# A change to a kernel

A Trainium2 kernel in raw Bass. Each change is traced through the code before it is run; then its result is given, and at the end why.

## The inputs

From the reference program:

~~~python
kernel_name = 'mk_hybrid_d1_jaxref_r4_37da21'
~~~

The reference program's inputs, by name, type and shape:

~~~text
L0_attn_a_x: float32 [2, 2048, 256]
L0_attn_a_Wqkv: float32 [256, 192]
L0_attn_a_Wout: float32 [64, 256]
L0_attn_a_bout: float32 [256]
L0_attn_b_Wq: float32 [256, 256]
L0_attn_b_bq: float32 [256]
L0_attn_b_Wk: float32 [256, 256]
L0_attn_b_bk: float32 [256]
L0_attn_b_Wv: float32 [256, 256]
L0_attn_b_bv: float32 [256]
L0_attn_b_Wo: float32 [256, 256]
L0_attn_b_bo: float32 [256]
L0_ffn_ln_gamma: float32 [256]
L0_ffn_ln_beta: float32 [256]
L0_ffn_abel_w: float32 [256, 256]
L0_ffn_abel_b: float32 [256]
L0_ffn_moe_gate_w: float32 [256, 8]
L0_ffn_moe_gate_b: float32 [8]
L0_ffn_ew1: float32 [8, 256, 512]
L0_ffn_eb1: float32 [8, 512]
L0_ffn_ew2: float32 [8, 512, 256]
L0_ffn_eb2: float32 [8, 256]
L0_ffn_gens: float32 [3, 256, 256]
L0_ffn_gc_w: float32 [512, 1]
L0_ffn_gc_b: float32 [1]
~~~

## The kernel

This version passes the check below. Parts that the changes do not touch are left out, as marked.

~~~python
from contextlib import ExitStack
import concourse.bass as bass
from concourse import mybir
F32, F32R, BF16, I32 = mybir.dt.float32, mybir.dt.float32r, mybir.dt.bfloat16, mybir.dt.int32
ACT, ALU, AX = mybir.ActivationFunctionType, mybir.AluOpType, mybir.AxisListType
P = 128
EPS = 1e-5
BANK = 512
LOWEST = -3.0e38
def build(nc, d, out):
    B, N, C = d["L0_attn_a_x"].shape
    HD = d["L0_attn_a_Wout"].shape[0]
    E, _, H = d["L0_ffn_ew1"].shape
# ... lines 14 to 16 left out
    T = B * N
    NT = T // P
    BT = N // P
    KC = C // P
# ... lines 21 to 31 stand in the diff
        def sb(name, shape, dt=F32):
            return ctx.enter_context(nc.sbuf_tensor(name, shape, dt))
        taken = []
        def sem(name):
            taken.append(nc.alloc_semaphore(name))
            return taken[-1]
        def release(first):
            nc.clear_and_free_semaphores(taken[first:])
            del taken[first:]
            nc.all_engine_barrier()
        def under(name, shape, dt):
            with nc.sbuf_tensor(name, shape, dt) as t:
                return t
# ... lines 45 to 51 stand in the diff
        ab = sb("ab", [P, NT, C])
        ew1 = sb("ew1", [P, KC, E, H])
        queries = under("queries", [P, 2, KC, N], F32)
        ew2 = sb("ew2", [P, HC, E, C])
        abw = sb("abw", [P, KC, C + E])
        gcw = sb("gcw", [P, 2, C])
        gcb = sb("gcb", [P, 1])
        eb1p = sb("eb1p", [2 * QROW + E, H], BF16)
        eb2p = sb("eb2p", [2 * QROW + E, C], BF16)
        abbp = sb("abbp", [2 * QROW + 1, C + E], BF16)
        vbp = sb("vbp", [2 * QROW + 1, C], BF16)
        sel = sb("sel", [2 * QROW + E, E, P], BF16)
# ... lines 64 to 66 left out
        gam = sb("gam", [P, KC])
        ident = sb("ident", [P, P])
        identb = sb("identb", [P, P], BF16)
        causal = sb("causal", [P, P], BF16)
        tri = sb("tri", [P, P], BF16)
        onesb = sb("onesb", [P, P], BF16)
        onesf = sb("onesf", [1, P])
# ... lines 74 to 80 stand in the diff
        ctxm = sb("ctxm", [HD + 1, B, C])
        wout = sb("wout", [HD, C])
        hmask = sb("hmask", [HD, HD])
# ... lines 84 to 90 stand in the diff
        high2 = nc.dram_tensor("high2", (E, P, HC * C), F32).ap()
        xs_out = nc.dram_tensor("residual", (NG, P, GT * C), F32).ap()
        ab_out = nc.dram_tensor("dense", (NG, P, GT * C), F32).ap()
        x_in = sem("x_in")
        class Arena:
            def __init__(self, flat):
                self.flat, self.at = flat, 0
            def take(self, *shape, dt=F32, rows=P):
                n = 1
                for s in shape:
                    n *= s
                w = n if dt in (F32, I32) else (n + 1) // 2
                v = self.flat[0:rows, self.at:self.at + w]
                self.at += w
                assert self.at <= self.flat.shape[1], self.at
                if dt != F32:
                    v = v.bitcast(dt)
                if len(shape) == 2:
                    v = v.rearrange("p (a b) -> p a b", a=shape[0])
                if len(shape) == 3:
                    v = v.rearrange("p (a b c) -> p a b c", a=shape[0], b=shape[1])
                return v
        def flat(t):
            return t[:].rearrange("p a b -> p (a b)")
        wqkv = flat(ab)[:, NT * C - KC * 3 * HD:].rearrange("p (c n) -> p c n", c=KC)
        R = flat(xh)[:, 0:KC * C].rearrange("p (c j) -> p c j", c=KC)
        def cols(view, bc):
            return view.unsqueeze(len(view.shape)).to_broadcast(list(view.shape) + [bc])
        def f32r(view):
            return view.bitcast(F32R)
        def psum(b, n=1):
            return bank[:, b:b + n, :].rearrange("p a b -> p (a b)")
        def copy(eng, o, i, scale=1.0):
            return eng.activation(o, i, ACT.Copy, scale=scale)
        def weights():
# ... lines 126 to 133 left out
            a2 = Arena(w)
# ... lines 135 to 143 left out
            row = a2.take(2, C, rows=1)
            frow = a2.take(C + E, rows=1)
            rem = a2.take(H, rows=E)
            rem2 = a2.take(C, rows=E)
            p2 = a2.take(H, rows=E, dt=BF16)
            gsum = a2.take(NROT * KC)
            gmx, gall = a2.take(1), a2.take(1)
            thr = a2.take(24)
            cmp = a2.take(24)
            sf, scf, scale = a2.take(1), a2.take(1), a2.take(1)
# ... lines 154 to 163 stand in the diff
            g_mx, g_all, A_ok, AT_ps, AT_ok = sem("g_mx"), sem("g_all"), sem("A_ok"), sem("AT_ps"), sem("AT_ok")
            horner_ps, X_ok, s_ok = sem("horner_ps"), sem("X_ok"), sem("s_ok")
            A2_ps, A2_ok, A3_ps, A3_ok, A3T_ps, A3T_ok = (sem("A2_ps"), sem("A2_ok"), sem("A3_ps"), sem("A3_ok"),
                                                          sem("A3T_ps"), sem("A3T_ok"))
            poly_ok, b_ok = sem("poly_ok"), sem("b_ok")
            sq_T, ET_ok, sq_Y = sem("sq_T"), sem("ET_ok"), sem("sq_Y")
            rot_T, rot_TS, rot_Y, rot_ok = sem("rot_T"), sem("rot_TS"), sem("rot_Y"), sem("rot_ok")
            eb2_T, eb2_TS, eb2_Y = sem("eb2_T"), sem("eb2_TS"), sem("eb2_Y")
            at_ps, at_ok, vb_ok = sem("at_ps"), sem("at_ok"), sem("vb_ok")
# ... lines 173 to 177 left out
            with nc.Block() as block:
                @block.sync
                def _(sp):
# ... lines 181 to 194 left out
                    for h in range(2):
                        sp.dma_start(gcw[:, h, :], d["L0_ffn_gc_w"][(1 - h) * C:(2 - h) * C, :].rearrange("n o -> (o n)")
                                     .partition_broadcast(P)).then_inc(w_small, 16)
                    sp.dma_start(gcb[:], d["L0_ffn_gc_b"].partition_broadcast(P)).then_inc(w_small, 16)
                    sp.wait_ge(w_gens, 16)
                    for c in range(KC):
                        sp.dma_start(ew1[:, c, :, :], d["L0_ffn_ew1"][:, c * P:(c + 1) * P, :].rearrange("e p h -> p e h")
                                     ).then_inc(w_ew, 16)
# ... lines 203 to 211 stand in the diff
                    def then(ins):
                        nonlocal n
                        n += 1
                        ins.then_inc(order, 1)
                        pool.wait_ge(order, n)
                    def select(t, pattern, base, cm, op, fill):
                        return pool.affine_select(out=t, in_=t, compare_op=op, fill=fill, base=base, pattern=pattern,
                                                  channel_multiplier=cm)
# ... lines 220 to 226 stand in the diff
                    then(pool.memset(ident[:], 0.0))
                    select(ident[:], [[-1, P]], 0, 1, ALU.not_equal, 1.0).then_inc(consts, 1)
                    then(pool.memset(eye, 0.0))
                    select(eye, [[P, KC], [-1, C]], 0, 1, ALU.not_equal, 1.0).then_inc(consts, 1)
                    then(pool.memset(identb[:], 0.0))
                    select(identb[:], [[-1, P]], 0, 1, ALU.not_equal, 1.0).then_inc(consts, 1)
                    then(pool.memset(zero[:], 0.0))
                    pool.memset(zero[:, C + 1:], -1.0).then_inc(zero_ok, 1)
                    then(pool.memset(tri[:], 1.0))
                    select(tri[:], [[1, P]], 0, -1, ALU.is_gt, 0.0).then_inc(consts, 1)
# ... lines 237 to 251 left out
                    pool.partition_all_reduce(gall, gmx, P, bass.bass_isa.ReduceOp.max).then_inc(g_all, 1)
                @block.vector
                def _(v):
                    n = 0
                    def then(ins):
                        nonlocal n
                        n += 1
                        ins.then_inc(dve, 1)
                        v.wait_ge(dve, n)
                    def parts(o, src, width, rows):
# ... lines 262 to 268 left out
                    v.wait_ge(iotas, 7)
# ... lines 270 to 462 left out
        def after(eng, semaphore, value):
            if not isinstance(value, int) or value >= 1:
                eng.wait_ge(semaphore, value)
        class Norm:
            def __init__(self, name, arena, ring=2):
# ... lines 468 to 474 left out
                self.stats_ok, self.sums_ok = sem(name + "_stats"), sem(name + "_sums")
                self.var_ok, self.arg_ok, self.root_ok = sem(name + "_var"), sem(name + "_arg"), sem(name + "_root")
            def statistics(self, v, n, tiles):
# ... lines 478 to 483 left out
                v.tensor_tensor(dif, st[:, :, 1], st[:, :, 4], ALU.subtract).then_inc(self.sums_ok, 1)
                v.tensor_tensor(m2, st[:, :, 2], st[:, :, 5], ALU.add).then_inc(self.sums_ok, 1)
                v.wait_ge(self.sums_ok, 3 * (n + 1))
                v.scalar_tensor_tensor(dif, dif, 0.25, dif, ALU.mult, ALU.mult).then_inc(self.var_ok, 1)
                v.wait_ge(self.var_ok, 2 * n + 1)
                v.scalar_tensor_tensor(var, m2, 1.0 / C, dif, ALU.mult, ALU.add).then_inc(self.var_ok, 1)
                v.wait_ge(self.var_ok, 2 * n + 2)
                v.tensor_scalar(self.arg[u][:, 0, :], var, EPS, None, ALU.add).then_inc(self.arg_ok, 1)
                v.tensor_scalar(self.arg[u][:, 1, :], var, 1.0 + EPS, EPS * EPS, ALU.mult, ALU.add).then_inc(self.arg_ok, 1)
            def roots(self, pool, n, many=1):
                u = n % self.ring
                at = slice(u * 2 * GT, (u + many) * 2 * GT)
                pool.wait_ge(self.arg_ok, 2 * (n + many))
                pool.tensor_tensor(self.roots_[:, at], self.args[:, at], mhalf[:, 0:1].to_broadcast([P, many * 2 * GT]), ALU.pow).then_inc(self.root_ok, 1)
        qT = work[0:HD + 1, 0:T]
        route = Arena(work[:, WORK - ROUTE:WORK])
        zab = route.take(NT)
# ... lines 501 to 507 stand in the diff
        tails = route.take(E, dt=I32)
        def context():
            a = Arena(flat(ab))
            ln = [a.take(GT, C) for _ in range(2)]
            lnT = [a.take(KC, BANK) for _ in range(2)]
# ... lines 513 to 518 left out
            nb_ok, ln_ok, lnT_ps, lnT_ok = sem("a_nb"), sem("a_ln"), sem("a_lnT_ps"), sem("a_lnT")
            kvq_ps, vq_ok, kmax_ok, ksh_ok = sem("a_kvq_ps"), sem("a_vq"), sem("a_kmax"), sem("a_kshift")
            kexp_ok, ksum_ok, k_ok, ctx_ps = sem("a_kexp"), sem("a_ksum"), sem("a_k"), sem("a_ctx_ps")
            cm_ok, m_ps, ones_ok, m_ok = sem("a_cm"), sem("a_m_ps"), sem("a_ones"), sem("a_m")
# ... lines 523 to 526 left out
            fold_T, fold_TS, fold_Y, fold_ok = sem("fold_T"), sem("fold_TS"), sem("fold_Y"), sem("fold_ok")
# ... lines 528 to 530 left out
            high1_ok, rest1_ok, ew1_ok, rest2_ok = sem("high1"), sem("rest1"), sem("ew1"), sem("rest2")
            st_high = sem("high2_stored")
            st1 = [sem(f"low1_stored{k}") for k in range(2)]
            st2 = [sem(f"low2_stored{k}") for k in range(4)]
# ... lines 535 to 537 left out
            with nc.Block() as block:
                @block.sync
                def _(sp):
                    for n in range(2 * E):
# ... lines 542 to 548 left out
                        if n % 2:
                            sp.dma_start(high2[n // 2].rearrange("p (h c) -> p h c", h=HC), ew2[:, :, n // 2, :]).then_inc(st_high, 16)
# ... lines 551 to 556 left out
                def _(pool):
                    pool.memset(work[HD:HD + 1, 0:T], 1.0).then_inc(ones_ok, 1)
# ... lines 559 to 716 left out
        def mixture(r):
# ... lines 718 to 725 left out
            mine = a.take(2, GT, E)
            eq, cand = mine[:, 0], mine[:, 1]
            cnt = [a.take(GT, E, dt=BF16) for _ in range(2)]
# ... lines 729 to 751 stand in the diff
            if r == 0:
                att_ps, x1_ok = s("att_ps"), s("x1")
            nb_ok, xh_ok, res_ok = s("nb"), s("xh"), s("res")
            xT_ps, xT_ok, ab_ps, gelu_ok, lg_ok = s("xT_ps"), s("xT"), s("dense_ps"), s("gelu"), s("logits")
            dve, cnt_ok, rank_ps, pos_ok, slot_ok, rows_ok = (s("order"), s("cnt"), s("rank_ps"), s("pos"), s("slot"), s("rows"))
# ... lines 757 to 759 left out
            tails_ok, padded, texp_ok, scat = s("tails"), s("padded"), s("texp"), s("scattered")
            x_ld = [s(f"x_loaded{k}") for k in range(RING)]
            y_st, back_ok, zy_ok = s("y_scattered"), s("back"), s("zy")
            xrT_ps, xhigh_ok, xrT_ok, up_ps, hid_ok = s("xrT_ps"), s("xhigh"), s("xrT"), s("up_ps"), s("hid")
            low_ld = s("weights_loaded")
# ... lines 765 to 771 stand in the diff
            sab_ok = s("shut_dense")
            FIRST = 2 * RING - 1
            TURNS = (SLOTS - 1 - FIRST) // RING
            HALF = GT // 2
            assert GT == 4
            TAIL = FIRST + TURNS * RING
# ... lines 778 to 789 stand in the diff
                @block.vector
                def _(v):
                    n = 0
                    def then(ins):
                        nonlocal n
                        n += 1
                        ins.then_inc(dve, 1)
                        v.wait_ge(dve, n)
# ... lines 798 to 805 left out
                    def normalise(g):
# ... lines 807 to 814 left out
                        for t in range(GT):
                            v.tensor_scalar(xh[:, g * GT + t, 0:C], xs[:, g * GT + t, :], nrm.root[q][:, 1, t:t + 1],
                                            nb[u][:, 1, t:t + 1], ALU.mult, ALU.add).then_inc(xh_ok, 1)
# ... lines 818 to 824 left out
                    def choose(g):
# ... lines 826 to 829 left out
                        v.tensor_copy(xh[:, tiles(g), C], token[:, tiles(g)]).then_inc(rows_ok, 1)
                        v.tensor_scalar(xh[:, tiles(g), C + 1], i1, float(E), None, ALU.add).then_inc(rows_ok, 1)
# ... lines 832 to 834 left out
                        v.tensor_tensor(dtop[:, tiles(g)], m2, m1, ALU.subtract).then_inc(d_ok, 1)
# ... lines 836 to 840 left out
                    def locate(g):
                        v.wait_ge(rank_ps, g + 1)
                        pos = lg[g % 2]
                        v.tensor_tensor(pos, ranks,
                                        ebase[:].unsqueeze(1).to_broadcast([P, GT, E]), ALU.add).then_inc(pos_ok, 1)
# ... lines 846 to 849 left out
                    def dense_gate(g):
                        v.wait_ge(gelu_ok, g + 1)
                        for t in range(g * GT, (g + 1) * GT):
                            after(v, zab_ok, t)
                            v.scalar_tensor_tensor(prod, ab[:, t, :], 1.0, gcw[:, 1, :], ALU.mult, ALU.mult,
                                                   accum_out=zab[:, t:t + 1]).then_inc(zab_ok, 1)
# ... lines 856 to 869 left out
                        if 1 <= g < NG - 1:
                            dense_gate(g - 1)
                    v.wait_ge(tot_ps, 1)
# ... lines 873 to 883 stand in the diff
                    then(v.tensor_tensor(cmpt, sx, tincl[:, 0:E - 1].unsqueeze(1).to_broadcast([P, SLOTS, E - 1]), ALU.is_ge))
                    then(v.tensor_reduce(texpf, cmpt, AX.X, ALU.add))
                    v.tensor_copy(texp, texpf).then_inc(texp_ok, 1)
                    then(v.tensor_tensor(weight, cmpt, ntile[:, 0:E - 1].unsqueeze(1).to_broadcast([P, SLOTS, E - 1]), ALU.mult))
# ... lines 888 to 894 stand in the diff
                    v.tensor_copy(trow, row).then_inc(texp_ok, 1)
                    v.tensor_scalar(done, tincl, 1.0, None, ALU.max).then_inc(texp_ok, 1)
                    v.wait_ge(ed_ok, 1)
                    then(v.tensor_scalar(wts[:, :, 0], dtop, 1.0, None, ALU.add))
                    then(v.reciprocal(wts[:, :, 0], wts[:, :, 0]))
                    then(v.tensor_tensor(wts[:, :, 1], dtop, wts[:, :, 0], ALU.mult))
                    def copy_x(j, k, turn):
# ... lines 902 to 931 stand in the diff
                    gate_part(SLOTS - 1, SLOTS - 1)
                    def small(ins):
                        nonlocal n
                        n += 1
                        ins.then_inc(dve, 1)
                    def results(g, t):
                        if 0 <= g < NG:
                            q, i = res[g % RING], g * GT + t
                            v.wait_ge(y2_ok, i + 1)
                            v.scalar_tensor_tensor(q[:, t, 0, 0:C], q[:, t, 0, 0:C], gw2[g % 2][:, t, 0:1], q[:, t, 1, 0:C],
                                                   ALU.mult, ALU.add).then_inc(y1_ok, 1)
                    def whole(g, h):
                        if g >= 0:
# ... lines 945 to 947 left out
                            v.tensor_tensor(o, o, res[g % RING][:, h * HALF:(h + 1) * HALF, 0, 0:C], ALU.add).then_inc(x2_ok, 1)
                    for g in range(NG + 2):
                        u = g % 2
                        if g < NG:
                            v.wait_ge(y_ld[g % RING], 16 * (g // RING + 1))
# ... lines 953 to 971 left out
                            v.tensor_tensor(gw2[u], wts[:, tiles(g), :], cols(gate[u], 2), ALU.mult).then_inc(gate_ok, 1)
                            v.tensor_tensor(shut[u], z[u], gate[u], ALU.mult).then_inc(gate_ok, 1)
# ... lines 974 to 980 left out
                def _(pool):
                    for g in range(4):
                        nrm.roots(pool, g)
                    for h in range(NG):
# ... lines 985 to 987 left out
                        pool.wait_ge(slot_ok, h + 1)
                        for t in range(h * GT, (h + 1) * GT):
                            for k in range(2):
# ... lines 991 to 1012 stand in the diff
                            i = slice(g * GT + h * HALF, g * GT + (h + 1) * HALF)
                            pool.tensor_tensor(xs[:, i, :], xs[:, i, :], ab[:, i, :], ALU.add).then_inc(xab_ok, 1)
                @block.sync
                def _(sp):
# ... lines 1017 to 1021 left out
                    def fetch_weights(e):
# ... lines 1023 to 1025 left out
                        sp.dma_start(low1_in[:, e].rearrange("p c h -> p (c h)"), low1[e]).then_inc(low_ld, 16)
                        sp.dma_start(low2_in[:, e].rearrange("p h c -> p (h c)"), low2[e]).then_inc(low_ld, 16)
                        if r == 1:
                            sp.dma_start(ew2[:, :, e, :], high2[e].rearrange("p (h c) -> p h c", h=HC)).then_inc(low_ld, 16)
                    assert E == NG
                    EARLY = 3
                    for g in range(NG):
# ... lines 1033 to 1042 stand in the diff
                    sp.wait_ge(texp_ok, 3)
                    for g in range(NG):
                        if g < E - 1:
                            sp.wait_ge(dn_ps, sp.value_load(done[0:1, g:g + 1], min_val=1, max_val=SLOTS))
                        else:
                            sp.wait_ge(dn_ps, SLOTS)
# ... lines 1049 to 1055 stand in the diff
                        sp.dma_start(res[g % RING].rearrange("p t k c -> p t (k c)"), y[:, tiles(g), :]).then_inc(y_ld[g % RING], 16)
                    if r == 1:
                        o = out.rearrange("b (n p) c -> p (b n) c", p=P)
                        for g in range(NG):
# ... lines 1060 to 1063 left out
                def _(act):
                    for g in range(NG + 1):
                        if g < NG:
                            act.wait_ge(xT_ps, g + 1)
                            after(act, ab_ps, g - 1)
                            copy(act, xT[g % 2].rearrange("p c n -> p (c n)"), psum(2, 2)).then_inc(xT_ok, 1)
# ... lines 1070 to 1075 left out
                            copy(act, lg[g % 2], logits).then_inc(lg_ok, 1)
                        if g >= 1:
                            act.wait_ge(ab_ps, g)
                            act.activation(ab[:, tiles(g - 1), :].rearrange("p t c -> p (t c)"), psum(4, 2), ACT.Gelu
                                           ).then_inc(gelu_ok, 1)
                    act.wait_ge(d_ok, NG)
# ... lines 1082 to 1104 stand in the diff
                    for g in range(NG + 1):
                        h = g - 1
                        if g >= 1:
                            act.wait_ge(gate_ok, 2 * (h + 1))
                            for t in range(GT):
                                copy(act, res[h % RING][:, t, 1, 0:C], res[h % RING][:, t, 1, 0:C], gw2[h % 2][:, t, 1:2]).then_inc(y2_ok, 1)
# ... lines 1111 to 1113 left out
                        if g >= 1:
                            for t in range(GT):
                                i = h * GT + t
                                copy(act, ab[:, i, :], ab[:, i, :], shut[h % 2][:, t:t + 1]).then_inc(sab_ok, 1)
                @block.tensor
                def _(pe):
# ... lines 1120 to 1137 left out
                    def route(g):
# ... lines 1139 to 1148 left out
                    def rank(g):
# ... lines 1150 to 1154 left out
                        pe.matmul(o, onesb[:], run[g % 2].unsqueeze(1).to_broadcast([P, GT, E]), start=False, stop=False,
                                  skip_group_check=True)
# ... lines 1157 to 1165 left out
                    for g in range(NG + 1):
# ... lines 1167 to 1172 left out
                        if g < NG:
                            route(g)
                        if g >= 1:
                            rank(g - 1)
                        if g == 1:
                            dense(0)
                    pe.wait_ge(run_ok, NG)
# ... lines 1180 to 1225 stand in the diff
                            behind = before is not None
                            ahead = up(j, k, e, [] if is_last(j) else [j + 1])
                            if not is_last(j):
# ... lines 1229 to 1242 stand in the diff
            prob = [w.take(N) for _ in range(2)]
            pw = Arena(work[:, 2 * 2 * BANK:])
            ln = [pw.take(GT, C) for _ in range(2)]
            assert pw.at <= 2 * N
# ... lines 1247 to 1249 left out
            nb_ok, ln_ok, lnT_ps = sem("b_nb"), sem("b_ln"), sem("b_lnT_ps")
            whigh_ok, wlow_ok = sem("b_whigh"), sem("b_wlow")
            khigh_ok, klow_ok, qhigh_ok, vhigh_ok, phigh_ok = (sem("b_khigh"), sem("b_klow"), sem("b_qhigh"), sem("b_vhigh"),
                                                               sem("b_phigh"))
            q_ps, v_ps, q_ok, v_ok = sem("b_q_ps"), sem("b_v_ps"), sem("b_q"), sem("b_v")
            sc_ps, max_ok, exp_ok = sem("b_sc_ps"), sem("b_max"), sem("b_exp")
            pT_ps, pT_ok, pv_ok, inv_ok, x3_ok = sem("b_pT_ps"), sem("b_pT"), sem("b_pv"), sem("b_inv"), sem("b_x3")
            GB = NG // B
            chunks = [(b, i, c) for b in range(B) for i in range(BT) for c in range(i // GT + 1)]
            at = {x: n for n, x in enumerate(chunks)}
# ... lines 1260 to 1262 left out
            def weight(which, part, c, some):
# ... lines 1264 to 1268 left out
            with nc.Block() as block:
# ... lines 1270 to 1274 left out
                def _(v):
                    def normalise(g):
# ... lines 1277 to 1279 left out
                        v.scalar_tensor_tensor(nb[u], nrm.sum[u], -0.5, nrm.root[u][:, 0, :], ALU.mult, ALU.mult).then_inc(nb_ok, 1)
                        v.wait_ge(nb_ok, g + 1)
                        after(v, lnT_ps, g - 1)
                        for t in range(GT):
                            v.tensor_scalar(ln[u][:, t, :], xs[:, g * GT + t, :], nrm.root[u][:, 0, t:t + 1],
                                            nb[u][:, t:t + 1], ALU.mult, ALU.add).then_inc(ln_ok, 1)
                    def low_keys(g):
                        m = slice(g % GB * BANK, (g % GB + 1) * BANK)
                        v.wait_ge(khigh_ok, g + 1)
                        v.tensor_tensor(f32r(keys[:, 1, :, m]), bank[:, 0:2, :], keys[:, 0, :, m], ALU.subtract).then_inc(klow_ok, 1)
                    def low_queries_values(g):
# ... lines 1291 to 1293 left out
                        for c in range(KC):
                            v.scalar_tensor_tensor(f32r(queries[:, 1, c, m]), bank[:, 2 + c, :], qbias[:, c:c + 1], queries[:, 0, c, m],
                                                   ALU.add, ALU.subtract).then_inc(q_ok, 1)
                        v.wait_ge(vhigh_ok, g + 1)
                        ts = slice(l * GT, (l + 1) * GT)
                        v.tensor_tensor(f32r(values[:, 1, ts, :].rearrange("p t c -> p (t c)")), psum(4, 2),
                                        values[:, 0, ts, :].rearrange("p t c -> p (t c)"), ALU.subtract).then_inc(v_ok, 1)
# ... lines 1301 to 1371 left out
                def _(pe):
                    def split(o, left, right, start, stop):
                        for q, (x, y) in enumerate(((0, 0), (0, 1), (1, 0))):
                            last = pe.matmul(o, f32r(left(x)), f32r(right(y)), start=(start and q == 0), stop=(stop and q == 2),
                                             skip_group_check=True)
                        return last
# ... lines 1378 to 1483 left out
~~~

## The check

Each version is built for the chip and then run in the instruction-level simulator with its race detector on. The run must end, and the outputs must be finite and agree with the reference within bounds. A version can fail by a data race, a semaphore race, a deadlock, NaN or inf, wrong values, a read of memory that it has not written, or a refusal by the build. The simulator fills memory that was never written with NaN and refuses most reads of bytes that still belong to an earlier tile. The race detector takes semaphore waits and drains, with what follows from them, as order. Queue order serves between TensorE's matmuls and transposes, except in the row-tile case below; on another engine it does not order a compute instruction's write after an earlier compute instruction's read, whatever the distance. It also counts as data races, when nothing orders them, two engines on one PSUM bank and 32-partition quadrant, reads included; two matmuls from different row tiles of one tiling mode into one bank and quadrant; and two Pool instructions in which different Q7 cores both read or both write the same 16 partitions, the cores being counted from each operand's start partition. A wait on an engine's compute instruction covers its earlier compute instructions. Most reads of SBUF or PSUM bytes last written under another tensor's name are refused, padding included.

## Change 1, to the kernel above

~~~diff
--- before.py
+++ after.py
@@ -21,11 +21,13 @@
     HC = H // P
     GT = BANK // P
     NG = NT // GT
-    SLOTS = 2 * T // P + E - 1
-    REGION = T + P
+    TILE = 2 * P
+    SUB = TILE // P
+    SLOTS = 2 * T // TILE + E - 1
+    REGION = T + TILE
     CW = C + 2
     WORK = 7168
-    ROUTE = 669
+    ROUTE = 623
     QROW = 32
     ctx = ExitStack()
     with ctx:
@@ -45,7 +47,7 @@
         low1_in = under("low1_in", [P, E, KC, H], F32)
         xs = sb("xs", [P, NT, C])
         keys = under("keys", [P, 2, KC, N], F32)
-        rows = under("rows", [P, 2, 2, (KC + HC) * P], F32)
+        rows = under("rows", [P, 2 * 2 * (KC + HC) * TILE + 2 * KC * H], F32)
         xh = sb("xh", [P, NT, CW])
         values = under("values", [P, 2, BT, C], F32)
         low2_in = under("low2_in", [P, E, HC, C], F32)
@@ -74,7 +76,7 @@
         mhalf = sb("mhalf", [P, 2 * GT])
         eidx = sb("eidx", [P, E])
         ebase = sb("ebase", [P, E])
-        steps = sb("steps", [P, NT])
+        steps = sb("steps", [P, T // TILE])
         sidx = sb("sidx", [P, SLOTS])
         zero = sb("zero", [P, CW])
         token = sb("token", [P, NT])
@@ -84,7 +86,7 @@
         shares = under("shares", [P, 2, 2, BANK], F32)
         work = sb("work", [P, WORK])
         bank = ctx.enter_context(nc.psum_tensor("bank", [P, 8, BANK], F32))
-        xg = nc.dram_tensor("slots_in", (E * REGION + P, CW), F32).ap()
+        xg = nc.dram_tensor("slots_in", (E * REGION + TILE, CW), F32).ap()
         yg = nc.dram_tensor("results", (2 * T + 2 * P, CW), F32).ap()
         low1 = nc.dram_tensor("low1", (E, P, KC * H), F32).ap()
         low2 = nc.dram_tensor("low2", (E, P, HC * C), F32).ap()
@@ -154,10 +156,10 @@
             sqi = a2.take(1, dt=I32)
             ki = a2.take(24, dt=I32)
             ei, bi = a2.take(E, dt=I32), a2.take(E, dt=I32)
-            ti, ri, zi = a2.take(NT, dt=I32), a2.take(NT, dt=I32), a2.take(1, dt=I32)
+            ti, ri, zi = a2.take(T // TILE, dt=I32), a2.take(NT, dt=I32), a2.take(1, dt=I32)
             ji = a2.take(SLOTS, dt=I32)
             w_small, w_ew, w_gens, w_proj = sem("w_small"), sem("w_ew"), sem("w_gens"), sem("w_proj")
-            zero_ok, zeroed = sem("zero_ok"), sem("blank_tile")
+            zero_ok = sem("zero_ok")
             consts, iotas, order = sem("consts"), sem("iotas"), sem("pool_order")
             bsel_ok, beta_mm, row_ok = sem("bsel_ok"), sem("beta_mm"), sem("row_ok")
             dve = sem("dve_order")
@@ -203,9 +205,6 @@
                     for c in range(HC):
                         sp.dma_start(ew2[:, c, :, :], d["L0_ffn_ew2"][:, c * P:(c + 1) * P, :].rearrange("e p h -> p e h")
                                      ).then_inc(w_ew, 16)
-                    sp.wait_ge(zero_ok, 2)
-                    sp.dma_start(xg[E * REGION:E * REGION + P, :], zero[:]).then_inc(zeroed, 16)
-                    sp.wait_ge(zeroed, 16)
                 @block.gpsimd
                 def _(pool):
                     n = 0
@@ -220,7 +219,7 @@
                     pool.iota(ki, pattern=[[1, 24]], base=127, channel_multiplier=0).then_inc(iotas, 1)
                     pool.iota(ei, pattern=[[1, E]], base=-E, channel_multiplier=0).then_inc(iotas, 1)
                     pool.iota(bi, pattern=[[REGION, E]], base=0, channel_multiplier=0).then_inc(iotas, 1)
-                    pool.iota(ti, pattern=[[P, NT]], base=0, channel_multiplier=0).then_inc(iotas, 1)
+                    pool.iota(ti, pattern=[[TILE, T // TILE]], base=0, channel_multiplier=0).then_inc(iotas, 1)
                     pool.iota(ri, pattern=[[2 * P, NT]], base=0, channel_multiplier=2).then_inc(iotas, 1)
                     pool.iota(zi, pattern=[[0, 1]], base=2 * T, channel_multiplier=2).then_inc(iotas, 1)
                     pool.iota(ji, pattern=[[1, SLOTS]], base=0, channel_multiplier=0).then_inc(iotas, 1)
@@ -501,7 +500,7 @@
         oh = route.take(2 * NT, E, dt=BF16).rearrange("p (k t) e -> p k t e", k=2)
         dtop, wts = route.take(NT), route.take(NT, 2)
         slot = route.take(2, NT, dt=I32)
-        either = route.take(2 * SLOTS)
+        either = route.take(max(2 * SLOTS, C // 2))
         prod = either[:, 0:C // 2].bitcast(BF16)
         texp, trow = (either[:, q * SLOTS:(q + 1) * SLOTS].bitcast(I32) for q in range(2))
         texpf = route.take(SLOTS)
@@ -729,23 +728,26 @@
             run = [a.take(E, dt=BF16) for _ in range(2)]
             lg = [a.take(GT, E) for _ in range(2)]
             rt = Arena(work[:, 0:T])
-            ones, total = rt.take(NT), rt.take(E)
+            ones, total = rt.take(E), rt.take(E)
             done = rt.take(E, dt=I32)
             ntile, tincl, ends = rt.take(E), rt.take(E), rt.take(E)
-            cmpn, cmpt, weight = rt.take(E, NT), rt.take(SLOTS, E - 1), rt.take(SLOTS, E - 1)
+            cmpn, cmpt, weight = rt.take(E, T // TILE), rt.take(SLOTS, E - 1), rt.take(SLOTS, E - 1)
             tf, row, used = rt.take(SLOTS), rt.take(SLOTS), rt.take(SLOTS)
             z, gate, shut = ([rt.take(GT) for _ in range(2)] for _ in range(3))
             zz, gw2 = ([rt.take(GT, 2) for _ in range(2)] for _ in range(2))
             RING = 4
-            x = Arena(flat(xh))
-            x.take(2 * 2 * (KC + HC) * P)
-            xr = [x.take(CW) for _ in range(RING)]
-            xrT = [rows[:, u, :, 0:KC * P] for u in range(2)]
-            hid = [x.take(H) for _ in range(2)]
-            hidT = [rows[:, u, :, KC * P:] for u in range(2)]
-            yr = [x.take(CW) for _ in range(RING)]
-            junk = x.take(C)
-            back = [x.take(1, dt=I32) for _ in range(RING)]
+            parts = Arena(rows[:])
+            xrT = [parts.take(2, KC * TILE) for _ in range(2)]
+            hidT = [parts.take(2, HC * TILE) for _ in range(2)]
+            w1 = parts.take(2, KC * H)
+            x = Arena(flat(xh)[:, parts.at:])
+            back = [x.take(SUB, dt=I32) for _ in range(RING)]
+            free = Arena(work[:, T:WORK - ROUTE])
+            xr = [free.take(SUB, CW) for _ in range(RING)]
+            junk = free.take(C)
+            yr = [rt.take(SUB, CW) for _ in range(RING)]
+            hid = rt.take(HC * TILE)
+            pads = hid[:, 0:SUB * CW].rearrange("p (u c) -> p u c", u=SUB)
             cb = Arena(flat(xh))
             res = [cb.take(GT, 2 * CW).rearrange("p t (k c) -> p t k c", k=2) for _ in range(RING)]
             s = lambda name: sem(f"m{r}_" + name)
@@ -765,7 +767,8 @@
             WEIGHTS = 48 if r == 1 else 32
             spilled = [s(f"spilled{k}") for k in range(4)]
             BACK = 32 * NG // 4
-            hidT_ps, hhigh_ok, hidT_ok, dn_ps, y_ok = s("hidT_ps"), s("hhigh"), s("hidT"), s("down_ps"), s("y")
+            w1_high, w1_low = s("w1_high"), s("w1_low")
+            hhigh_ok, hidT_ok, dn_ps, y_ok = s("hhigh"), s("hidT"), s("down_ps"), s("y")
             y_ld = [s(f"results_loaded{k}") for k in range(RING)]
             z_ok, ez_ok, gate_ok, y2_ok, xab_ok, y1_ok, x2_ok, o_st = (
                 s("z"), s("ez"), s("gate"), s("y2"), s("xab"), s("y1"), s("x2"), s("stored"))
@@ -778,12 +781,16 @@
             ranks = bank[:, 7, 0:GT * E].rearrange("p (t e) -> p t e", t=GT)
             logits = bank[:, 6, 0:GT * E].rearrange("p (t e) -> p t e", t=GT)
             tiles = lambda g: slice(g * GT, (g + 1) * GT)
+            def slots(at):
+                return xg[bass.ds(at, TILE), :].rearrange("(u p) c -> p u c", p=P)
             def over_tiles(eng, step=None, run=None):
                 run = run or (lambda tiles: [step(*t) for t in tiles])
                 run([(j, j % RING, j // RING) for j in range(FIRST)])
                 with eng.Fori(0, TURNS) as i:
                     run([(i * RING + k, k % RING, i + k // RING) for k in range(FIRST, FIRST + RING)])
                 run([(j, j % RING, j // RING) for j in range(TAIL, SLOTS)])
+            def expert(eng, j):
+                return eng.value_load(texp[0:1, j:j + 1] if isinstance(j, int) else texp[0:1, bass.ds(j, 1)], min_val=0, max_val=E - 1)
             def is_last(j):
                 return isinstance(j, int) and j == SLOTS - 1
             with nc.Block() as block:
@@ -873,11 +880,14 @@
                     then(v.tensor_copy(total, bank[:, 6, 0:E]))
                     then(v.tensor_tensor(ends, total, ebase[:], ALU.add))
                     v.tensor_copy(tails, ends).then_inc(tails_ok, 1)
+                    for u in range(SUB):
+                        then(v.tensor_copy(pads[:, u, :], zero[:]))
+                    v.tensor_scalar(pads[:, 1, C:C + 1], zero[:, C:C + 1], -1.0, None, ALU.add).then_inc(tails_ok, 1)
                     for g in range(NG - 2, NG):
                         dense_gate(g)
                     v.wait_ge(zab_ok, NT)
                     then(v.memset(ones, 1.0))
-                    then(v.tensor_tensor(cmpn, cols(total, NT), steps[:].unsqueeze(1).to_broadcast([P, E, NT]), ALU.is_gt))
+                    then(v.tensor_tensor(cmpn, cols(total, T // TILE), steps[:].unsqueeze(1).to_broadcast([P, E, T // TILE]), ALU.is_gt))
                     then(v.tensor_reduce(ntile, cmpn, AX.X, ALU.add))
                     then(v.tensor_tensor_scan(tincl, ones[:, 0:E], ntile, 0.0, ALU.mult, ALU.add))
                     sx = cols(sidx[:], E - 1)
@@ -888,7 +898,7 @@
                     then(v.tensor_reduce(row, weight, AX.X, ALU.add))
                     then(v.tensor_tensor(row, sidx[:], row, ALU.subtract))
                     then(v.tensor_scalar(tf, texpf, float(REGION), float(-E * REGION), ALU.mult, ALU.add))
-                    then(v.scalar_tensor_tensor(row, row, float(P), tf, ALU.mult, ALU.add))
+                    then(v.scalar_tensor_tensor(row, row, float(TILE), tf, ALU.mult, ALU.add))
                     then(v.tensor_scalar(used, sidx[:], tincl[:, E - 1:E], None, ALU.is_lt))
                     then(v.tensor_tensor(row, row, used, ALU.mult))
                     then(v.tensor_scalar(row, row, float(E * REGION), None, ALU.add))
@@ -902,30 +912,42 @@
                         v.wait_ge(xhigh_ok, j + 1)
                         after(v, up_ps, j - 1)
                         q = xrT[k % 2]
-                        v.tensor_tensor(f32r(q[:, 1]), bank[:, k % 2, 0:C], q[:, 0], ALU.subtract).then_inc(xrT_ok, 1)
+                        v.tensor_tensor(f32r(q[:, 1]), bank[:, k % 2, 0:KC * TILE], q[:, 0], ALU.subtract).then_inc(xrT_ok, 1)
+                    def low_weights(j):
+                        e = expert(v, j)
+                        v.wait_ge(low_ld, e * WEIGHTS + WEIGHTS)
+                        after(v, up_ps, j)
+                        v.tensor_copy(f32r(w1[:, 1, :].rearrange("p (o c h) -> p o c h", o=1, c=KC)), low1_in[:, bass.ds(e, 1), :, :]
+                                      ).then_inc(w1_low, 1)
                     def route_back(j, k):
                         b = k % RING
-                        after(v, y_st, 16 * (j - RING + 1))
+                        after(v, y_st, 16 * SUB * (j - RING + 1))
                         e = texpf[:, j:j + 1] if isinstance(j, int) else texpf[:, bass.ds(j, 1)]
-                        v.scalar_tensor_tensor(back[b], xr[b][:, C + 1:], e, xr[b][:, C:C + 1], ALU.not_equal, ALU.add
+                        v.scalar_tensor_tensor(back[b], xr[b][:, :, C + 1], e, xr[b][:, :, C], ALU.not_equal, ALU.add
                                                ).then_inc(back_ok, 1)
                     def gate_part(j, k):
                         v.wait_ge(y_ok, j + 1)
-                        after(v, zy_ok, j)
-                        y = yr[k % RING]
-                        v.scalar_tensor_tensor(junk, y[:, 0:C], 1.0, gcw[:, 0, :], ALU.mult, ALU.mult,
-                                               accum_out=y[:, C:C + 1]).then_inc(zy_ok, 1)
+                        for u in range(SUB):
+                            after(v, zy_ok, SUB * j + u)
+                            y = yr[k % RING][:, u, :]
+                            v.scalar_tensor_tensor(junk, y[:, 0:C], 1.0, gcw[:, 0, :], ALU.mult, ALU.mult,
+                                                   accum_out=y[:, C:C + 1]).then_inc(zy_ok, 1)
                     def step(j, k, turn):
                         if not is_last(j):
+                            low_weights(j + 1)
                             copy_x(j + 1, k + 1, turn)
                         v.wait_ge(hhigh_ok, j + 1)
                         after(v, dn_ps, j - 1)
                         q = hidT[k % 2]
-                        v.tensor_tensor(f32r(q[:, 1]), bank[:, 4 + k % 2, :], q[:, 0], ALU.subtract).then_inc(hidT_ok, 1)
+                        v.tensor_tensor(f32r(q[:, 1]), hid, q[:, 0], ALU.subtract).then_inc(hidT_ok, 1)
                         if not isinstance(j, int) or j >= 1:
                             gate_part(j - 1, k - 1)
                         if not is_last(j):
                             route_back(j + 1, k + 1)
+                    v.wait_ge(scat, 16 * 2 * NT)
+                    for y in yr:
+                        then(v.memset(y[:, :, C + 1:], 0.0))
+                    low_weights(0)
                     copy_x(0, 0, 0)
                     route_back(0, 0)
                     over_tiles(v, step)
@@ -991,22 +1013,23 @@
                                 pool.indirect_dma_start(out=xg, out_offset=bass.IndirectOffsetOnAxis(ap=slot[:, k, t:t + 1], axis=0),
                                                         in_=xh[:, t, :], in_offset=None).then_inc(scat, 16)
                     pool.wait_ge(texp_ok, 2)
-                    pool.wait_ge(padded, 16 * E)
+                    pool.wait_ge(padded, 16 * (E + 1))
                     pool.wait_ge(scat, 16 * 2 * NT)
                     def fetch(j):
                         at = pool.value_load(trow[0:1, j:j + 1], min_val=0, max_val=E * REGION)
-                        pool.dma_start(xr[j % RING], xg[bass.ds(at, P), :]).then_inc(x_ld[j % RING], 16)
+                        pool.dma_start(xr[j % RING], slots(at)).then_inc(x_ld[j % RING], 16)
                     for j in range(RING):
                         fetch(j)
                     for j in range(SLOTS):
                         if j + RING < SLOTS:
                             pool.wait_ge(back_ok, j + 1)
                             fetch(j + RING)
-                        pool.wait_ge(zy_ok, j + 1)
+                        pool.wait_ge(zy_ok, SUB * (j + 1))
                         pool.wait_ge(back_ok, j + 1)
-                        after(pool, y_st, 16 * j)
-                        pool.indirect_dma_start(out=yg, out_offset=bass.IndirectOffsetOnAxis(ap=back[j % RING], axis=0),
-                                                in_=yr[j % RING], in_offset=None).then_inc(y_st, 16)
+                        after(pool, y_st, 16 * SUB * j)
+                        for u in range(SUB):
+                            pool.indirect_dma_start(out=yg, out_offset=bass.IndirectOffsetOnAxis(ap=back[j % RING][:, u:u + 1], axis=0),
+                                                    in_=yr[j % RING][:, u, :], in_offset=None).then_inc(y_st, 16)
                     for g in range(NG):
                         for h in range(2):
                             pool.wait_ge(sab_ok, GT * g + HALF * (h + 1))
@@ -1033,10 +1056,11 @@
                         spill(g)
                         if 0 <= g - 3 < EARLY:
                             fetch_weights(g - 3)
-                    sp.wait_ge(tails_ok, 1)
+                    sp.wait_ge(tails_ok, 2)
                     for e in range(E):
                         at = sp.value_load(tails[0:1, e:e + 1], min_val=e * REGION, max_val=e * REGION + T)
-                        sp.dma_start(xg[bass.ds(at, P), :], zero[:]).then_inc(padded, 16)
+                        sp.dma_start(slots(at), pads).then_inc(padded, 16)
+                    sp.dma_start(xg[E * REGION:E * REGION + TILE, :].rearrange("(u p) c -> p u c", p=P), pads).then_inc(padded, 16)
                     sp.wait_ge(x_ld[RING - 1], 16)
                     for e in range(EARLY, E):
                         fetch_weights(e)
@@ -1049,7 +1073,7 @@
                         sp.wait_ge(spilled[g % 4], BACK + 32 * (g // 4))
                         for o, i in ((xs, xs_out), (ab, ab_out)):
                             sp.dma_start(o[:, tiles(g), :].rearrange("p t c -> p (t c)"), i[g]).then_inc(spilled[g % 4], 16)
-                    sp.wait_ge(y_st, 16 * SLOTS)
+                    sp.wait_ge(y_st, 16 * SUB * SLOTS)
                     y = yg[0:2 * T, :].rearrange("(t p k) c -> p t (k c)", p=P, k=2)
                     for g in range(NG):
                         after(sp, x2_ok, 2 * (g - RING + 1))
@@ -1082,23 +1106,33 @@
                     act.activation(dtop, dtop, ACT.Exp).then_inc(ed_ok, 1)
                     def copy_y(j, k, turn):
                         act.wait_ge(dn_ps, j + 1)
-                        after(act, y_st, 16 * (j - RING + 1))
-                        copy(act, yr[k % RING][:, 0:C], bank[:, 6 + k % 2, 0:C]).then_inc(y_ok, 1)
+                        after(act, y_st, 16 * SUB * (j - RING + 1))
+                        copy(act, yr[k % RING][:, :, 0:C], bank[:, 6 + k % 2, :].rearrange("p (u c) -> p u c", u=SUB)).then_inc(y_ok, 1)
                     def high_x(j, k):
                         act.wait_ge(xrT_ps, j + 1)
                         after(act, up_ps, j - 1)
-                        copy(act, f32r(xrT[k % 2][:, 0]), bank[:, k % 2, 0:C]).then_inc(xhigh_ok, 1)
+                        copy(act, f32r(xrT[k % 2][:, 0]), bank[:, k % 2, 0:KC * TILE]).then_inc(xhigh_ok, 1)
+                    def high_weights(j):
+                        e = expert(act, j)
+                        after(act, up_ps, j)
+                        copy(act, f32r(w1[:, 0, :].rearrange("p (c o h) -> p c o h", c=KC, o=1)), ew1[:, :, bass.ds(e, 1), :]
+                             ).then_inc(w1_high, 1)
                     def step(j, k, turn):
+                        if not is_last(j):
+                            high_weights(j + 1)
                         act.wait_ge(up_ps, j + 1)
-                        after(act, hidT_ps, j - 1)
-                        act.activation(hid[k % 2], bank[:, 2 + k % 2, :], ACT.Gelu).then_inc(hid_ok, 1)
+                        after(act, hidT_ok, j)
+                        act.activation(hid, psum(2 + k % 2 * 2, 2), ACT.Gelu).then_inc(hid_ok, 1)
                         if not is_last(j):
                             high_x(j + 1, k + 1)
+                        act.wait_ge(hid_ok, j + 1)
+                        after(act, dn_ps, j - 1)
+                        copy(act, f32r(hidT[k % 2][:, 0]), hid).then_inc(hhigh_ok, 1)
                         if not isinstance(j, int) or j >= 1:
                             copy_y(j - 1, (k - 1) % RING, turn if k >= 1 else turn - 1)
-                        act.wait_ge(hidT_ps, j + 1)
-                        after(act, dn_ps, j - 1)
-                        copy(act, f32r(hidT[k % 2][:, 0]), bank[:, 4 + k % 2, :]).then_inc(hhigh_ok, 1)
+                    act.wait_ge(texp_ok, 1)
+                    act.wait_ge(scat, 16 * 2 * NT)
+                    high_weights(0)
                     high_x(0, 0)
                     over_tiles(act, step)
                     copy_y(SLOTS - 1, (SLOTS - 1) % RING, (SLOTS - 1) // RING)
@@ -1180,46 +1214,52 @@
                     pe.wait_ge(lg_ok, NG)
                     pe.matmul(bank[:, 6, 0:E], onesb[:], run[NG % 2], start=True, stop=True).then_inc(tot_ps, 1)
                     pe.wait_ge(texp_ok, 1)
-                    def expert(j):
-                        return pe.value_load(texp[0:1, j:j + 1] if isinstance(j, int) else texp[0:1, bass.ds(j, 1)],
-                                             min_val=0, max_val=E - 1)
-                    def split(o, rows, chunks, high, low):
-                        for c in range(chunks):
-                            hi, lo = (f32r(rows[:, q, c * P:(c + 1) * P]) for q in range(2))
-                            pe.matmul(o, hi, f32r(high(c)), start=(c == 0), stop=False)
-                            pe.matmul(o, hi, f32r(low(c)), start=False, stop=False)
-                            pe.matmul(o, lo, f32r(high(c)), start=False, stop=False)
+                    def split(o, left, right, first):
+                        for q, (x, y) in enumerate(((0, 0), (0, 1), (1, 0))):
+                            pe.matmul(o, f32r(left(x)), f32r(right(y)), start=(first and q == 0), stop=False, skip_group_check=True)
                     def turn_x(j, k, turn):
                         pe.wait_ge(x_ld[k % RING], turn * 16 + 16)
                         after(pe, xrT_ok, j - 1)
                         for c in range(KC):
-                            last = pe.transpose(bank[:, k % 2, c * P:(c + 1) * P], xr[k % RING][:, c * P:(c + 1) * P], ident[:])
+                            for u in range(SUB):
+                                last = pe.transpose(bank[:, k % 2, c * TILE + u * P:c * TILE + (u + 1) * P],
+                                                    xr[k % RING][:, u, c * P:(c + 1) * P], ident[:])
                         last.then_inc(xrT_ps, 1)
                     def up(j, k, e, load):
                         pe.wait_ge(low_ld, e * WEIGHTS + WEIGHTS)
+                        pe.wait_ge(w1_high, j + 1)
+                        pe.wait_ge(w1_low, j + 1)
                         pe.wait_ge(xrT_ok, j + 1)
                         after(pe, hid_ok, j - 1)
-                        o = bank[:, 2 + k % 2, :]
-                        split(o, xrT[k % 2], KC, lambda c: ew1[:, c, bass.ds(e, 1), :], lambda c: low1_in[:, bass.ds(e, 1), c, :])
-                        loaded = [expert(t) for t in load]
-                        pe.matmul(o, sel[:, bass.ds(e, 1), :], eb1p[:], start=False, stop=True).then_inc(up_ps, 1)
+                        own = bass.ds(e, 1)
+                        for m in range(HC):
+                            h = slice(m * P, (m + 1) * P)
+                            o = bank[:, 2 + k % 2 * 2 + m * TILE // BANK, m * TILE % BANK:m * TILE % BANK + TILE]
+                            for c in range(KC):
+                                split(o, lambda x: w1[:, x, c * H + m * P:c * H + (m + 1) * P],
+                                      lambda y: xrT[k % 2][:, y, c * TILE:(c + 1) * TILE], c == 0)
+                            if m == HC - 1:
+                                loaded = [expert(pe, t) for t in load]
+                            last = pe.matmul(o, eb1p[:, h], sel[:, own, 0:1].to_broadcast([2 * QROW + E, 1, TILE]), start=False, stop=True,
+                                             skip_group_check=True)
+                        last.then_inc(up_ps, 1)
                         return loaded
-                    def turn_h(j, k):
-                        pe.wait_ge(hid_ok, j + 1)
-                        after(pe, hidT_ok, j - 1)
-                        for c in range(HC):
-                            last = pe.transpose(bank[:, 4 + k % 2, c * P:(c + 1) * P], hid[k % 2][:, c * P:(c + 1) * P], ident[:])
-                        last.then_inc(hidT_ps, 1)
                     def down(j, k, e):
                         pe.wait_ge(hidT_ok, j + 1)
                         after(pe, y_ok, j - 1)
-                        o = bank[:, 6 + k % 2, 0:C]
-                        split(o, hidT[k % 2], HC, lambda c: ew2[:, c, bass.ds(e, 1), :], lambda c: low2_in[:, bass.ds(e, 1), c, :])
-                        pe.matmul(o, sel[:, bass.ds(e, 1), :], eb2p[:], start=False, stop=True).then_inc(dn_ps, 1)
+                        own = bass.ds(e, 1)
+                        for u in range(SUB):
+                            o = bank[:, 6 + k % 2, u * C:(u + 1) * C]
+                            for m in range(HC):
+                                at = m * TILE + u * P
+                                split(o, lambda x: hidT[k % 2][:, x, at:at + P],
+                                      lambda y: low2_in[:, own, m, :] if y else ew2[:, m, own, :], m == 0)
+                            last = pe.matmul(o, sel[:, own, :], eb2p[:], start=False, stop=True, skip_group_check=True)
+                        last.then_inc(dn_ps, 1)
                     kept = [pe.alloc_register(f"m{r}_expert{q}") for q in range(2)]
                     def run_tiles(run):
                         if isinstance(run[0][0], int) and run[0][0] == 0:
-                            e, before = expert(0), None
+                            e, before = expert(pe, 0), None
                         else:
                             e, before = (pe.snap(q, min_val=0, max_val=E - 1) for q in kept)
                         for j, k, turn in run:
@@ -1229,14 +1269,13 @@
                                 turn_x(j + 1, k + 1, turn + (k + 1) // RING)
                             if behind:
                                 down(j - 1, k - 1, before)
-                            turn_h(j, k)
                             before, e = e, ahead[0] if ahead else None
                         if e is not None:
                             pe.reg_mov(kept[0], e)
                             pe.reg_mov(kept[1], before)
                     turn_x(0, 0, 0)
                     over_tiles(pe, run=run_tiles)
-                    down(SLOTS - 1, SLOTS - 1, expert(SLOTS - 1))
+                    down(SLOTS - 1, SLOTS - 1, expert(pe, SLOTS - 1))
         def attention():
             w = Arena(work[:])
             w.take(2 * 2 * BANK)
~~~

### Trace

1. Hunks in order.
- Constants: `TILE`=256, `SUB`=2, `SLOTS`, `REGION`, `ROUTE`=623.
- `rows` becomes flat; `steps`, `ti` take `T // TILE` columns; `xg` grows.
- `zeroed` and the blank-tile DMA leave `weights()`; `zero_ok` stays.
- `either` sized by a max.
- Mixture arenas: `xrT`, `hidT`, `w1` in `rows`; `back` in `xh`; `xr`, `junk` in `work[T:]`; `yr`, `hid`, `pads` in `rt`.
- New semaphores `w1_high`, `w1_low`; `hidT_ps` goes. Helpers `slots`, `expert`.
- VectorE: `pads`, `low_weights`, per-`u` `gate_part`, `yr` memsets.
- GpSimd and SP: counts scaled by `SUB`, padding from `pads`.
- ScalarE: `high_weights`, Gelu over two banks into one `hid`.
- TensorE: `up` transposed on banks 2 to 5, `down` per `u`, `turn_h` removed.

2. Shapes. `assert E == NG`, `GT`=4; `psum(4, 2)` over `GT*C` gives C=256, KC=2; the old up bank gives H=512, HC=4. The old `ROUTE`: with NT=32, E=8, SLOTS=71, the printed takes sum to 32+256+32+64+64+142+71+8 = 669, the old constant. So T=4096. New SLOTS = 32+7 = 39: 32+256+32+64+64+128+39+8 = 623, matching. `texp` and `trow` need 78 of the 128 words.

3. Space in words. `parts`: 2048+4096+2048 = 8192; `rows` = 6144+2048 = 8192; `xh` has 32·258 = 8256; `back` sits at 8192 to 8199. `free` has 7168−623−4096 = 2449 words and needs 4·516+256 = 2320. `rt` before `yr`: 48+128+819 is too much by one term: three takes of `SLOTS, E-1` are only two (546), plus 117, plus 24+32, giving 895. `yr` spans 895 to 2958, `hid` 2959 to 3982, under 4096. Loop: FIRST=7, TURNS=(38−7)//4=7, TAIL=35, so tiles 0 to 38 are all covered.

4. Does `rt` overwrite `qT` while it is read? `qT` covers `work[0:HD+1, 0:T]`. `pads` is written after `v.wait_ge(tot_ps, 1)`, the same point at which the old `total` entered `rt`; `tot_ps` follows `pe.wait_ge(lg_ok, NG)`, and TensorE's earlier matmuls complete in order, as the Trainium skill's PSUM page states. Where arena `a` lies is left out; `xr` is first written after `scat` is full and `texp_ok` 2.

5. `pads` against `hid`. Copies use `then`; the last write lifts `tails_ok` to 2, SP waits 2. The first Gelu needs `up_ps` 1, `xrT_ok` 1, `xrT_ps` 1, `x_ld[0]` 16, and that fetch follows `pool.wait_ge(padded, 16 * (E + 1))`. All nine padding reads end before `hid` is written. `padded` is waited on only at its full 144.

6. Blank rows in round 1. Padding now rewrites `xg[E*REGION:]` each round; scatters and padding touch disjoint rows (`tails` = total + base, at most `e*REGION+T`, plus 256 stays inside REGION). Pad rows carry column `C+1` = −1, so `not_equal` adds 1 to column C. For u=1, column C is lowered by 1, so its target is `zero[C]`, against `zero[C]+1` for u=0: with base 2T and multiplier 2, rows 2T+2p and 2T+2p+1. The two scatters in flight together hit different dump rows, and `after(pool, y_st, 32*j)` orders tile j−1.

7. `y_st` as a counter. It moves by 32 per tile; tile j's pair issues only after 32·j, and all waits are multiples of 32, so each value has one meaning. SP waits 32·39 = 1248, the total.

8. `w1` lies at `rows` words 6144 to 8191, over `xh` tiles. First writers: `high_weights(0)` after `act.wait_ge(scat, ...)`, `low_weights(0)` after `v.wait_ge(scat, ...)`. TensorE reads of `xh` precede `tot_ps`, which precedes `texp_ok`; ScalarE waits `texp_ok` 1. Rewrites for j wait `up_ps` ≥ j, which covers `up(j−1)`. `up(j)` waits both weight semaphores at j+1.

9. Register loads from `texp`. ScalarE has `act.wait_ge(texp_ok, 1)` before `expert(act, 0)`. VectorE writes with `v.tensor_copy(texp, texpf).then_inc(texp_ok, 1)`, followed by `then(v.tensor_tensor(weight, ...))`; that wait covers the earlier copy. `either` also holds `prod`, closed by `v.wait_ge(zab_ok, NT)`.

10. Single `hid`. Gelu j waits `hidT_ok` ≥ j, VectorE's read of tile j−1. ScalarE's own copy of j−1 is covered since `hidT_ok` j follows `v.wait_ge(hhigh_ok, j)`. The copy waits `hid_ok` j+1. VectorE reads after `hhigh_ok` j+1.

11. PSUM. `up`: k even, m=0..3 go to bank 2 [0:256], 2 [256:512], 3, 3; k odd to banks 4, 5. Groups are sequential, so m=1's start clears bits of a finished group only. `after(pe, hid_ok, j - 1)` frees the pair used by j−2. Banks 4, 5 last held the dense result; `up(1)` follows `xrT_ok` 2, after `dense_gate(NG-1)` waited `gelu_ok` NG. `down`: two sequential groups in bank 6+k%2, guarded by `y_ok` j−1. Banks 0, 1: VectorE reads after `xhigh_ok`.

12. Deadlock, tile j. PE: `up(j)`, `turn_x(j+1)`, `down(j-1)`. ACT: `high_weights(j+1)` needs `up_ps` j+1; Gelu needs `hidT_ok` j from VectorE step j−1, which needs `hhigh_ok` j and `dn_ps` j−2; `high_x(j+1)` needs `xrT_ps` j+2. `turn_x(j+1)` needs the fetch after `back_ok` j−2, in Pool iteration j−3, after `zy_ok` for tile j−4 and scatters of j−5. All earlier steps. VectorE's `low_ld` wait depends on SP, gated by `x_ld[3]` 16 only. No cycle.

13. `back` against `res`, both `xh`: `res` loads follow `y_st` 1248. `route_back` reads `xr[b]` after `copy_x`, which follows `xhigh_ok`, `xrT_ps`, `x_ld`. The refetch waits `back_ok` j+1, which covers the transposes through the same chain.

14. `yr` columns: 0:C from ScalarE, C from the accumulator, C+1 from the memsets with `then`. All written before the scatter. Rewrite of column C for j follows `y_ok`, after `y_st` 32·(j−3). `junk` rewrites wait `zy_ok`.

15. Operands. In `up` the register-held offset now sits on the moving operand of the bias matmul, `sel`, while `w1` is static as stationary against a static `xrT`; `eb1p[:, h]` is [72,128] bf16 against a broadcast `sel` column, giving bias per partition. In `down`, `split` pairs (0,0), (0,1), (1,0) give hi·`ew2`, hi·`low2_in`, lo·`ew2`, correct. `up` gives the three matching terms. Whether the builder accepts a register offset with a stride-0 broadcast, or on ScalarE and VectorE reads, the Trainium skill does not say. `high_weights` reads `ew1` without `low_ld`; `ew1` is finished in `context()`.

16. Weighing. Space, counts and orders close; no fault follows from the printed lines. The riskiest new access is the Gelu write into `hid` over `pads`, closed by `pool.wait_ge(padded, 16 * (E + 1))`. Residual risk lies in left-out arena `a` and in builder acceptance of dynamic operands. A pass is forecast.

Verdict before the run: it passes the check (chance of passing: 66 in 100).

### Result

The version passed the check.

## Why change 1 passed

A near version read memory that it had not written, or went out of bounds:

~~~text
RuntimeError: Attempt to read data for sbuf tensor work (id: 46) accessed memory that's partially uninitialized
~~~

From that version to this one:

~~~diff
--- before.py
+++ after.py
@@ -946,4 +946,6 @@
                             route_back(j + 1, k + 1)
                     v.wait_ge(scat, 16 * 2 * NT)
+                    for y in yr:
+                        then(v.memset(y[:, :, C + 1:], 0.0))
                     low_weights(0)
                     copy_x(0, 0, 0)
~~~

The weak place is the move of `yr` from the `xh` arena into `rt`, which is `work[:, 0:T]`. The scatter `in_=yr[j % RING][:, u, :]` reads all CW = 258 columns, taking C = 256. `copy_y` writes `0:C`, and `gate_part` writes column C through `accum_out`. Column C+1 has one writer, `then(v.memset(y[:, :, C + 1:], 0.0))`.

The near version lacks that loop and stopped on a partially uninitialized read of `work`. The message names no instruction; the scatter is the likely reader. The rule comes from the check and the message: most reads covering bytes never written are refused, as this one of `work` was.

The earlier kernel also left column C+1 of `yr` without a writer of its own. There `yr` lay in `xh`, words 5128 to 6159, which `normalise` and `choose` had filled under that name. In `work`, `qT` covers only partitions `0:HD + 1`; other earlier writers are left out.

The memsets are ordered before the scatter. Each is waited on by `then`, and Pool waits `zy_ok`, which VectorE raises later.

The printed readers of `res` use `0:C` only, so the stale column may be harmless on a chip (not run).

The trace in hindsight. Step 14 decided it: it listed a writer for every `yr` column, "C+1 from the memsets". Step 16 named the `hid` write over `pads` as riskiest; removing that wait was not run.

Step 12 is false in "gated by `x_ld[3]` 16 only": `sp.wait_ge(tails_ok, 2)` also precedes the fetches for experts `EARLY` to `E - 1`, the fetches for the first `EARLY` experts come before both waits, and part of `fetch_weights` is left out. No cycle follows, since `tails_ok` rises before `low_weights(0)`.

Some steps rested on left-out lines: 4 (arena `a`), 6 (the value of `zero[:, C]`), 8 (TensorE's reads of `xh`), 15 ("finished in `context()`").

The pass settles step 15's doubt: the build accepts those register-offset operands.

To carry over. When a buffer that a DMA reads whole moves into another tensor's arena, list a writer under the new tensor's name for every column and partition read, unused trailing columns included.
